# Split-precision fp32r products for the aggregation matmul, with hi/lo staging spread over ACT and Pool and the per-tile residual work moved one tile later

A Trainium2 kernel in raw Bass, reviewed for correctness before it was run.

## The reference

~~~python
import numpy as np
import jax
import jax.numpy as jnp
def _softmax(x, axis=-1):
    return jax.nn.softmax(x, axis=axis)
def _gelu(x):
    return jax.nn.gelu(x, approximate=True)
def _silu(x):
    return jax.nn.silu(x)
def _sigmoid(x):
    return jax.nn.sigmoid(x)
def _layernorm(x, axis=-1, eps=1e-05):
    m = jnp.mean(x, axis=axis, keepdims=True)
    v = jnp.var(x, axis=axis, keepdims=True)
    return (x - m) / jnp.sqrt(v + eps)
def _scatter_add(tgt, idx, src, axis=0):
    return tgt.at[idx].add(src)
def _segment_sum(src, seg, n):
    return jax.ops.segment_sum(src, seg, n)
kernel_name = 'mk_adj_resnorm_d1_adj_r2_c579a3'
def setup_inputs(seed: int=0):
    np.random.seed(seed)
    _w = jnp.asarray
    def _rec_inputs():
        import jax
        import jax.numpy as jnp
        _gk = jax.random.key(seed)
        x = -0.0002928 + 1 * jax.random.normal(jax.random.fold_in(_gk, 1), (4096, 256), jnp.float32)
        _a = jax.random.bernoulli(jax.random.fold_in(_gk, 2), 0.00195312, (4096, 4096))
        _a = jnp.logical_or(_a, jnp.swapaxes(_a, -1, -2))
        _a = jnp.logical_or(_a, jnp.eye(4096, dtype=bool))
        _af = _a.astype(jnp.float32)
        _af = _af * jax.random.uniform(jax.random.fold_in(_gk, 3), (4096, 4096), jnp.float32, 0.05, 5.41998)
        adj = _af
        return (x, adj)
    x, adj = _rec_inputs()
    def _L0_gnn_setup():
        import jax, jax.numpy as jnp
        import numpy as np
        N = 4096
        D = 256
        EPS = 1e-12
        key = jax.random.key(seed)
        k1, k2 = jax.random.split(key)
        cur = jax.random.normal(k1, (N, D), dtype=jnp.float32)
        incidence_m = jax.random.normal(k2, (N, N), dtype=jnp.float32)
        return {'cur': cur, 'incidence_m': incidence_m}
    _L0_gnn_all = _L0_gnn_setup()
    _L0_gnn_in = {k: v for k, v in _L0_gnn_all.items() if k in ()}
    del _L0_gnn_all
    return {'x': x, 'adj': adj}
def reference(x, adj):
    import jax
    import jax.numpy as jnp
    def _L0_gnn_ref(cur, incidence_m):
        import jax, jax.numpy as jnp
        import numpy as np
        N = 4096
        D = 256
        EPS = 1e-12
        mask = incidence_m > 0
        head = jax.lax.stop_gradient(mask.astype(incidence_m.dtype))
        head = head / jnp.maximum(jnp.sqrt(jnp.sum(head * head, axis=-1, keepdims=True)), EPS)
        inc = incidence_m + head
        edge_fea = inc @ cur
        edge_degree = jnp.sum(inc, axis=-1, keepdims=True)
        return edge_fea / edge_degree
    x = _layernorm(x + _L0_gnn_ref(x, adj), axis=-1)
    return x
_drawn_inputs = setup_inputs
def setup_inputs(seed=0):
    import zlib
    import numpy as np
    out = dict(_drawn_inputs(seed))
    spreads = {}
    factors = {}
    for name, (base, spread) in spreads.items():
        noise = np.random.default_rng([zlib.crc32(name.encode()), seed]).standard_normal(out[name].shape)
        drawn = base * np.exp(spread * noise) if base else spread * noise
        out[name] = jnp.asarray(drawn.astype(out[name].dtype))
    for name, factor in factors.items():
        out[name] = (out[name] * factor).astype(out[name].dtype)
    return out
~~~

## The kernel before

This version passed the check below.

~~~python
import concourse.bass as bass
from concourse import mybir
from contextlib import ExitStack
def gnn_resnorm_kernel(nc: bass.Bass, x: bass.AP, adj: bass.AP, out: bass.AP):
    fp32 = mybir.dt.float32
    bf16 = mybir.dt.bfloat16
    ALU = mybir.AluOpType
    ACT = mybir.ActivationFunctionType
    P = 128
    N, D = x.shape
    TILES = N // P
    SQ = 32
    G = P // SQ
    COLS = N // G
    B = COLS // SQ
    EPS = 1e-5
    SIGN_SCALE = 2.0 ** 60
    SIGN_BIAS = -2.0 ** -90
    SLOT = 16 * G
    adj_v = adj.rearrange("(t q r) (g c) -> t g r q c", q=G, r=SQ, g=G)
    x_v = x.rearrange("(g b j) d -> g j b d", g=G, j=SQ)
    x_rows = x.rearrange("(t p) d -> t p d", p=P)
    out_rows = out.rearrange("(t p) d -> t p d", p=P)
    ctx = ExitStack()
    with ctx:
        def sb(name, shape, dt):
            return ctx.enter_context(nc.sbuf_tensor(name, shape, dt))
        def pb(name, shape, dt):
            return ctx.enter_context(nc.psum_tensor(name, shape, dt))
        def sem(name):
            return ctx.enter_context(nc.semaphore(name))
        raw = sb("raw", [P, 2, G, COLS], fp32)
        inc = sb("inc", [P, G, COLS], fp32)
        incT = sb("incT", [P, 2, B, G, SQ], fp32)
        xk = sb("xk", [P, B, D], fp32)
        xres = sb("xres", [P, 2, D], fp32)
        sign_out = sb("sign_out", [P, 2, COLS], bf16)
        sign_sum = sb("sign_sum", [P, 2, G], fp32)
        count = sb("count", [P, 2, G], fp32)
        norm = sb("norm", [P, 2, G], fp32)
        deg_part = sb("deg_part", [P, 2, G], fp32)
        half = sb("half", [P, G], fp32)
        minus_half = sb("minus_half", [P, 1], fp32)
        sign_bias = sb("sign_bias", [P, 1], fp32)
        quad_sum = sb("quad_sum", [P, P], fp32)
        own_quarter = sb("own_quarter", [P, G], fp32)
        deg_pick = sb("deg_pick", [P, G], fp32)
        deg = sb("deg", [P, 1], fp32)
        rdeg = sb("rdeg", [P, 1], fp32)
        y = sb("y", [P, 2, D], fp32)
        stats = sb("stats", [P, 6], fp32)
        stats_seen = sb("stats_seen", [P, 1], fp32)
        mean_var = sb("mean_var", [P, 2, 2], fp32)
        var_eps = sb("var_eps", [P, 2], fp32)
        rstd = sb("rstd", [P, 2], fp32)
        result = sb("result", [P, 2, D], fp32)
        scaled = [pb(f"scaled{i}", [P, COLS], fp32) for i in range(2)]
        edge = [pb(f"edge{i}", [P, 512], fp32) for i in range(2)]
        count_ps = pb("count_ps", [P, 512], fp32)
        deg_ps = pb("deg_ps", [P, 512], fp32)
        raw_in = [[sem(f"raw_in{s}{q}") for q in range(G)] for s in range(2)]
        xk_in = sem("xk_in")
        xres_in = [sem(f"xres_in{s}") for s in range(2)]
        consts_ready = sem("consts_ready")
        const_step = sem("const_step")
        signs_ready = sem("signs_ready")
        count_summed = sem("count_summed")
        count_ready = sem("count_ready")
        norm_ready = sem("norm_ready")
        scaled_ready = sem("scaled_ready")
        inc_ready = sem("inc_ready")
        incT_ready = sem("incT_ready")
        edge_ready = sem("edge_ready")
        deg_summed = sem("deg_summed")
        dve_step = sem("dve_step")
        y_ready = sem("y_ready")
        var_ready = sem("var_ready")
        rstd_ready = sem("rstd_ready")
        result_ready = sem("result_ready")
        stored = [sem(f"stored{s}") for s in range(2)]
        block = ctx.enter_context(nc.Block())
        PAIRS = TILES // 2
        @block.sync
        def _(sp):
            def load_quarter(t, s, u, q, reuse):
                if reuse:
                    sp.wait_ge(inc_ready, G * t - 2 * G + q + 1)
                for g in range(G):
                    sp.dma_start(raw[SQ * g:SQ * (g + 1), s, q, :], adj_v[t, g, :, q, :]).then_inc(raw_in[s][q], 16)
            def load_residual(t, s, reuse):
                if reuse:
                    sp.wait_ge(y_ready, t - 1)
                sp.dma_start(xres[:, s, :], x_rows[t]).then_inc(xres_in[s], 16)
            def store(t, s):
                sp.wait_ge(result_ready, t + 1)
                sp.dma_start(out_rows[t], result[:, s, :]).then_inc(stored[s], 16)
            for s in range(2):
                for q in range(G):
                    load_quarter(s, s, 0, q, False)
                load_residual(s, s, False)
            with sp.Fori(1, PAIRS) as u:
                for s in range(2):
                    t = 2 * u + s
                    for q in range(G):
                        load_quarter(t, s, u, q, True)
                    store(t - 2, s)
                    load_residual(t, s, True)
            for s in range(2):
                store(TILES - 2 + s, s)
            for s in range(2):
                sp.wait_ge(stored[s], 16 * PAIRS)
        @block.scalar
        def _(act):
            act.wait_ge(consts_ready, 1)
            def sign_quarter(t, s, u, q, reuse):
                act.wait_ge(raw_in[s][q], (u + 1) * SLOT)
                if reuse or q >= 2:
                    act.wait_ge(signs_ready, G * t + q - 1)
                nc.scalar.activation(sign_out[:, q % 2, :], raw[:, s, q, :], ACT.Sign, scale=SIGN_SCALE,
                                     bias=sign_bias[:, 0:1], accum_out=sign_sum[:, s, q:q + 1]).then_inc(signs_ready, 1)
            def scale_quarter(t, s, q, reuse):
                if q == 0:
                    act.wait_ge(norm_ready, t + 1)
                if reuse or q >= 2:
                    act.wait_ge(inc_ready, G * t + q - 1)
                nc.scalar.mul(scaled[q % 2][:, :], raw[:, s, q, :], norm[:, s, q:q + 1]).then_inc(scaled_ready, 1)
            for g in range(G):
                act.dma_start(xk[SQ * g:SQ * (g + 1), :, :], x_v[g]).then_inc(xk_in, 16)
            for q in range(G):
                sign_quarter(0, 0, 0, q, False)
            def tile(t, s, u, u_next, reuse, more=True):
                for q in range(G):
                    scale_quarter(t, s, q, reuse)
                    if more:
                        sign_quarter(t + 1, 1 - s, u_next, q, True)
            tile(0, 0, 0, 0, False)
            tile(1, 1, 0, 1, True)
            with act.Fori(1, PAIRS - 1) as u:
                tile(2 * u, 0, u, u, True)
                tile(2 * u + 1, 1, u, u + 1, True)
            tile(TILES - 2, 0, PAIRS - 1, PAIRS - 1, True)
            tile(TILES - 1, 1, PAIRS - 1, PAIRS, True, more=False)
        @block.gpsimd
        def _(pool):
            nc.gpsimd.memset(quad_sum[:, :], 0.0).then_inc(const_step, 1)
            nc.gpsimd.memset(half[:, :], 0.5)
            nc.gpsimd.memset(minus_half[:, :], -0.5)
            nc.gpsimd.memset(sign_bias[:, :], SIGN_BIAS)
            nc.gpsimd.memset(own_quarter[:, :], 0.0).then_inc(const_step, 1)
            pool.wait_ge(const_step, 2)
            for g in range(G):
                v = quad_sum[:, :].rearrange("p (g j) -> p g j", g=G)
                nc.gpsimd.affine_select(out=v, in_=v, compare_op=ALU.not_equal, fill=0.5, base=-SQ * g,
                                        pattern=[[0, G], [-1, SQ]], channel_multiplier=1).then_inc(const_step, 1)
                pool.wait_ge(const_step, 3 + g)
            for g in range(G):
                last = nc.gpsimd.memset(own_quarter[SQ * g:SQ * (g + 1), g:g + 1], 2.0)
            last.then_inc(consts_ready, 1)
            def norm_of(t, s):
                pool.wait_ge(count_ready, t + 1)
                nc.gpsimd.tensor_tensor(norm[:, s, :], count[:, s, :], half[:, :], ALU.pow).then_inc(norm_ready, 1)
            def rstd_of(t, s):
                pool.wait_ge(var_ready, t + 1)
                nc.gpsimd.tensor_tensor(rstd[:, s:s + 1], var_eps[:, s:s + 1], minus_half[:, :],
                                        ALU.pow).then_inc(rstd_ready, 1)
            norm_of(0, 0)
            norm_of(1, 1)
            with pool.Fori(1, PAIRS) as u:
                for s in range(2):
                    t = 2 * u + s
                    rstd_of(t - 2, s)
                    norm_of(t, s)
            for s in range(2):
                rstd_of(TILES - 2 + s, s)
        @block.vector
        def _(dve):
            def count_of(t, s):
                dve.wait_ge(count_summed, t + 1)
                nc.vector.tensor_scalar(count[:, s, :], count_ps[:, 0:G], float(N // 2), 1.0,
                                        ALU.add, ALU.max).then_inc(count_ready, 1)
            def inc_quarter(t, s, q, reuse):
                if reuse:
                    dve.wait_ge(incT_ready, G * t - G + q + 1)
                dve.wait_ge(scaled_ready, G * t + q + 1)
                nc.vector.scalar_tensor_tensor(inc[:, q, :], raw[:, s, q, :], 0.0, scaled[q % 2][:, :],
                                               ALU.is_gt, ALU.add,
                                               accum_out=deg_part[:, s, q:q + 1]).then_inc(inc_ready, 1)
            def transpose_quarter(t, s, q, reuse):
                if reuse and q == 0:
                    dve.wait_ge(edge_ready, t - 1)
                dve.wait_ge(inc_ready, G * t + q + 1)
                nc.vector.transpose(incT[:, s, :, q, :],
                                    inc[:, q, :].rearrange("p (b j) -> p b j", j=SQ)).then_inc(incT_ready, 1)
            def residual(t, s, u):
                def step(ins, k):
                    ins.then_inc(dve_step, 1)
                    dve.wait_ge(dve_step, STEPS * t + k)
                dve.wait_ge(deg_summed, t + 1)
                step(nc.vector.scalar_tensor_tensor(deg_pick[:, :], deg_ps[:, 0:G], 1.0, own_quarter[:, :],
                                                    ALU.mult, ALU.mult, accum_out=deg[:, :]), 1)
                step(nc.vector.reciprocal(rdeg[:, :], deg[:, :]), 2)
                dve.wait_ge(xres_in[s], 16 * (u + 1))
                nc.vector.scalar_tensor_tensor(y[:, s, :], edge[s][:, 0:D], rdeg[:, :], xres[:, s, :],
                                               ALU.mult, ALU.add).then_inc(y_ready, 1)
                dve.wait_ge(y_ready, t + 1)
                step(nc.vector.bn_stats(stats[:, :], y[:, s, :]), 3)
                nc.vector.tensor_copy(stats_seen[:, :], stats[:, 0:1])
                step(nc.vector.bn_aggr(mean_var[:, s, :], stats[:, :]), 4)
                nc.vector.tensor_scalar(var_eps[:, s:s + 1], mean_var[:, s, 1:2], EPS, None,
                                        ALU.add).then_inc(var_ready, 1)
            def normalise(t, s, u, reuse):
                dve.wait_ge(rstd_ready, t + 1)
                if reuse:
                    dve.wait_ge(stored[s], 16 * u)
                nc.vector.tensor_scalar(result[:, s, :], y[:, s, :], mean_var[:, s, 0:1], rstd[:, s:s + 1],
                                        ALU.subtract, ALU.mult).then_inc(result_ready, 1)
            STEPS = 4
            count_of(0, 0)
            def tile(t, s, u, u_before, reuse, before=True, count_next=True, reuse_before=True, reuse_inc=True):
                inc_quarter(t, s, 0, reuse_inc)
                inc_quarter(t, s, 1, reuse_inc)
                transpose_quarter(t, s, 0, reuse)
                inc_quarter(t, s, 2, reuse_inc)
                transpose_quarter(t, s, 1, reuse)
                inc_quarter(t, s, 3, reuse_inc)
                if count_next:
                    count_of(t + 1, 1 - s)
                transpose_quarter(t, s, 2, reuse)
                transpose_quarter(t, s, 3, reuse)
                if before:
                    residual(t - 1, 1 - s, u_before)
                    normalise(t - 1, 1 - s, u_before, reuse_before)
            tile(0, 0, 0, 0, False, before=False, reuse_inc=False)
            tile(1, 1, 0, 0, False, reuse_before=False)
            tile(2, 0, 1, 0, True, reuse_before=False)
            tile(3, 1, 1, 1, True)
            with dve.Fori(2, PAIRS - 1) as u:
                tile(2 * u, 0, u, u - 1, True)
                tile(2 * u + 1, 1, u, u, True)
            tile(TILES - 2, 0, PAIRS - 1, PAIRS - 2, True)
            tile(TILES - 1, 1, PAIRS - 1, PAIRS - 1, True, count_next=False)
            residual(TILES - 1, 1, PAIRS - 1)
            normalise(TILES - 1, 1, PAIRS - 1, True)
        @block.tensor
        def _(pe):
            def sum_counts(t, s, reuse):
                pe.wait_ge(signs_ready, G * t + G)
                if reuse:
                    pe.wait_ge(count_ready, t)
                nc.tensor.matmul(count_ps[:, 0:G], quad_sum[:, :], sign_sum[:, s, :],
                                 start=True, stop=True).then_inc(count_summed, 1)
            def products(t, s, b0, b1, reuse=False):
                if b0 == 0:
                    pe.wait_ge(incT_ready, G * t + G)
                    if reuse:
                        pe.wait_ge(y_ready, t - 1)
                for b in range(b0, b1):
                    last = nc.tensor.matmul(edge[s][:, 0:D], incT[:, s, b, :, :].rearrange("p q j -> p (q j)"),
                                            xk[:, b, :], start=(b == 0), stop=(b == B - 1))
                if b1 == B:
                    last.then_inc(edge_ready, 1)
            def sum_degrees(t, s, reuse):
                if reuse:
                    pe.wait_ge(dve_step, 4 * t - 3)
                nc.tensor.matmul(deg_ps[:, 0:G], quad_sum[:, :], deg_part[:, s, :],
                                 start=True, stop=True).then_inc(deg_summed, 1)
            pe.wait_ge(consts_ready, 1)
            sum_counts(0, 0, False)
            sum_counts(1, 1, True)
            pe.wait_ge(xk_in, 16 * G)
            def tile(t, s, reuse, counts=True, first=False):
                products(t, s, 0, B // 2, reuse)
                if counts:
                    sum_counts(t + 2, s, True)
                products(t, s, B // 2, B)
                sum_degrees(t, s, not first)
            tile(0, 0, False, first=True)
            tile(1, 1, False)
            with pe.Fori(1, PAIRS - 1) as u:
                for s in range(2):
                    tile(2 * u + s, s, True)
            tile(TILES - 2, 0, True, counts=False)
            tile(TILES - 1, 1, True, counts=False)
_INS = ["x", "adj"]
def kernel(**inputs):
    import numpy as _np
    import concourse.bacc as _bacc
    from concourse import mybir as _mybir
    from concourse.bass_utils import run_bass_kernel_spmd as _run
    nc = _bacc.Bacc("TRN2", target_bir_lowering=False, num_devices=1)
    arrays, args = {}, []
    for name in _INS:
        a = _np.ascontiguousarray(inputs[name])
        arrays[f"in_{name}_dram"] = a
        args.append(nc.dram_tensor(f"in_{name}_dram", a.shape, _mybir.dt.from_np(a.dtype), kind="ExternalInput").ap())
    shape = inputs["x"].shape
    args.append(nc.dram_tensor("out_0_dram", shape, _mybir.dt.float32, kind="ExternalOutput").ap())
    gnn_resnorm_kernel(nc, *args)
    r = _run(nc, [arrays], core_ids=[0])
    return r.results[0]["out_0_dram"]
~~~

## The change

The change replaces the fp32 aggregation matmul by fp32r matmuls over a high and a low part of both operands, so that accuracy stays close to fp32 at a lower TensorE cost. ACT and Pool round the transposed quarters to `inc_hi`, Pool subtracts to get `inc_lo`, and x is split once at the start through a staging area borrowed from `incT`. One 512-column matmul gives hi·hi and hi·lo, and a second adds lo·hi to the upper half. Residual and normalise now run two tiles behind, so the longer chain of round, subtract and multiply does not stall VectorE.

~~~diff
--- before.py
+++ after.py
@@ -2,8 +2,9 @@
 from concourse import mybir
 from contextlib import ExitStack
 def gnn_resnorm_kernel(nc: bass.Bass, x: bass.AP, adj: bass.AP, out: bass.AP):
     fp32 = mybir.dt.float32
+    fp32r = mybir.dt.float32r
     bf16 = mybir.dt.bfloat16
     ALU = mybir.AluOpType
     ACT = mybir.ActivationFunctionType
     P = 128
@@ -30,12 +31,14 @@
         def sem(name):
             return ctx.enter_context(nc.semaphore(name))
         raw = sb("raw", [P, 2, G, COLS], fp32)
         inc = sb("inc", [P, G, COLS], fp32)
-        incT = sb("incT", [P, 2, B, G, SQ], fp32)
-        xk = sb("xk", [P, B, D], fp32)
+        incT = sb("incT", [P, G, B, SQ], fp32)
+        inc_hi = sb("inc_hi", [P, 2, B, G, SQ], fp32r)
+        inc_lo = sb("inc_lo", [P, 2, B, G, SQ], fp32r)
+        x_split = sb("x_split", [P, B, 2, D], fp32r)
         xres = sb("xres", [P, 2, D], fp32)
-        sign_out = sb("sign_out", [P, 2, COLS], bf16)
+        sign_out = sb("sign_out", [P, COLS], bf16)
         sign_sum = sb("sign_sum", [P, 2, G], fp32)
         count = sb("count", [P, 2, G], fp32)
         norm = sb("norm", [P, 2, G], fp32)
         deg_part = sb("deg_part", [P, 2, G], fp32)
@@ -46,8 +49,9 @@
         own_quarter = sb("own_quarter", [P, G], fp32)
         deg_pick = sb("deg_pick", [P, G], fp32)
         deg = sb("deg", [P, 1], fp32)
         rdeg = sb("rdeg", [P, 1], fp32)
+        y_main = sb("y_main", [P, D], fp32)
         y = sb("y", [P, 2, D], fp32)
         stats = sb("stats", [P, 6], fp32)
         stats_seen = sb("stats_seen", [P, 1], fp32)
         mean_var = sb("mean_var", [P, 2, 2], fp32)
@@ -58,9 +62,11 @@
         edge = [pb(f"edge{i}", [P, 512], fp32) for i in range(2)]
         count_ps = pb("count_ps", [P, 512], fp32)
         deg_ps = pb("deg_ps", [P, 512], fp32)
         raw_in = [[sem(f"raw_in{s}{q}") for q in range(G)] for s in range(2)]
-        xk_in = sem("xk_in")
+        x_in = [sem(f"x_in{i}") for i in range(2)]
+        x_hi_ready = sem("x_hi_ready")
+        x_lo_ready = sem("x_lo_ready")
         xres_in = [sem(f"xres_in{s}") for s in range(2)]
         consts_ready = sem("consts_ready")
         const_step = sem("const_step")
         signs_ready = sem("signs_ready")
@@ -69,8 +75,11 @@
         norm_ready = sem("norm_ready")
         scaled_ready = sem("scaled_ready")
         inc_ready = sem("inc_ready")
         incT_ready = sem("incT_ready")
+        hi_ready = sem("hi_ready")
+        hi_pool_ready = sem("hi_pool_ready")
+        lo_ready = sem("lo_ready")
         edge_ready = sem("edge_ready")
         deg_summed = sem("deg_summed")
         dve_step = sem("dve_step")
         y_ready = sem("y_ready")
@@ -79,11 +88,19 @@
         result_ready = sem("result_ready")
         stored = [sem(f"stored{s}") for s in range(2)]
         block = ctx.enter_context(nc.Block())
         PAIRS = TILES // 2
+        XB = B // 8
+        X_CHUNKS = B // XB
+        ACT_HI = 2
+        STEPS = 5
+        def x_stage(c):
+            return incT[:, 2 + c % 2, :, :].rearrange("p b j -> p (b j)").rearrange("p (b d) -> p b d", d=D)
+        def hi_of(s, q):
+            return inc_hi[:, s, :, q, :]
         @block.sync
         def _(sp):
-            def load_quarter(t, s, u, q, reuse):
+            def load_quarter(t, s, q, reuse):
                 if reuse:
                     sp.wait_ge(inc_ready, G * t - 2 * G + q + 1)
                 for g in range(G):
                     sp.dma_start(raw[SQ * g:SQ * (g + 1), s, q, :], adj_v[t, g, :, q, :]).then_inc(raw_in[s][q], 16)
@@ -95,52 +112,72 @@
                 sp.wait_ge(result_ready, t + 1)
                 sp.dma_start(out_rows[t], result[:, s, :]).then_inc(stored[s], 16)
             for s in range(2):
                 for q in range(G):
-                    load_quarter(s, s, 0, q, False)
+                    load_quarter(s, s, q, False)
+            for s in range(2):
+                for q in range(G):
+                    load_quarter(2 + s, s, q, True)
                 load_residual(s, s, False)
-            with sp.Fori(1, PAIRS) as u:
+            with sp.Fori(2, PAIRS) as u:
                 for s in range(2):
                     t = 2 * u + s
                     for q in range(G):
-                        load_quarter(t, s, u, q, True)
-                    store(t - 2, s)
-                    load_residual(t, s, True)
+                        load_quarter(t, s, q, True)
+                    store(t - 4, s)
+                    load_residual(t - 2, s, True)
+            for s in range(2):
+                store(TILES - 4 + s, s)
+                load_residual(TILES - 2 + s, s, True)
             for s in range(2):
                 store(TILES - 2 + s, s)
             for s in range(2):
                 sp.wait_ge(stored[s], 16 * PAIRS)
         @block.scalar
         def _(act):
-            act.wait_ge(consts_ready, 1)
-            def sign_quarter(t, s, u, q, reuse):
+            for c in range(X_CHUNKS):
+                if c >= 2:
+                    act.wait_ge(x_lo_ready, c - 1)
+                for g in range(G):
+                    act.dma_start(x_stage(c)[SQ * g:SQ * (g + 1)],
+                                  x_v[g, :, XB * c:XB * (c + 1), :]).then_inc(x_in[c % 2], 16)
+            def sign_quarter(t, s, u, q, first=False):
                 act.wait_ge(raw_in[s][q], (u + 1) * SLOT)
-                if reuse or q >= 2:
-                    act.wait_ge(signs_ready, G * t + q - 1)
-                nc.scalar.activation(sign_out[:, q % 2, :], raw[:, s, q, :], ACT.Sign, scale=SIGN_SCALE,
+                if not first:
+                    act.wait_ge(signs_ready, G * t + q)
+                nc.scalar.activation(sign_out[:, :], raw[:, s, q, :], ACT.Sign, scale=SIGN_SCALE,
                                      bias=sign_bias[:, 0:1], accum_out=sign_sum[:, s, q:q + 1]).then_inc(signs_ready, 1)
             def scale_quarter(t, s, q, reuse):
                 if q == 0:
                     act.wait_ge(norm_ready, t + 1)
                 if reuse or q >= 2:
                     act.wait_ge(inc_ready, G * t + q - 1)
                 nc.scalar.mul(scaled[q % 2][:, :], raw[:, s, q, :], norm[:, s, q:q + 1]).then_inc(scaled_ready, 1)
-            for g in range(G):
-                act.dma_start(xk[SQ * g:SQ * (g + 1), :, :], x_v[g]).then_inc(xk_in, 16)
+            def round_quarter(t, s, q, reuse):
+                if reuse:
+                    act.wait_ge(edge_ready, t - 1)
+                act.wait_ge(incT_ready, G * t + q + 1)
+                nc.scalar.copy(hi_of(s, q), incT[:, q, :, :]).then_inc(hi_ready, 1)
+            act.wait_ge(consts_ready, 1)
             for q in range(G):
-                sign_quarter(0, 0, 0, q, False)
-            def tile(t, s, u, u_next, reuse, more=True):
-                for q in range(G):
-                    scale_quarter(t, s, q, reuse)
-                    if more:
-                        sign_quarter(t + 1, 1 - s, u_next, q, True)
-            tile(0, 0, 0, 0, False)
-            tile(1, 1, 0, 1, True)
+                sign_quarter(0, 0, 0, q, first=(q == 0))
+            def tile(t, s, u_next, reuse_scaled=True, reuse_hi=True, more=True):
+                order = ["t0", "s0", "t1", "s1", "s2", "t2", "s3", "h0", "t3", "h1"]
+                for step in order:
+                    q = int(step[1])
+                    if step[0] == "t":
+                        scale_quarter(t, s, q, reuse_scaled)
+                    elif step[0] == "h":
+                        round_quarter(t, s, q, reuse_hi)
+                    elif more:
+                        sign_quarter(t + 1, 1 - s, u_next, q)
+            tile(0, 0, 0, reuse_scaled=False, reuse_hi=False)
+            tile(1, 1, 1, reuse_hi=False)
             with act.Fori(1, PAIRS - 1) as u:
-                tile(2 * u, 0, u, u, True)
-                tile(2 * u + 1, 1, u, u + 1, True)
-            tile(TILES - 2, 0, PAIRS - 1, PAIRS - 1, True)
-            tile(TILES - 1, 1, PAIRS - 1, PAIRS, True, more=False)
+                tile(2 * u, 0, u)
+                tile(2 * u + 1, 1, u + 1)
+            tile(TILES - 2, 0, PAIRS - 1)
+            tile(TILES - 1, 1, PAIRS, more=False)
         @block.gpsimd
         def _(pool):
             nc.gpsimd.memset(quad_sum[:, :], 0.0).then_inc(const_step, 1)
             nc.gpsimd.memset(half[:, :], 0.5)
@@ -162,19 +199,50 @@
             def rstd_of(t, s):
                 pool.wait_ge(var_ready, t + 1)
                 nc.gpsimd.tensor_tensor(rstd[:, s:s + 1], var_eps[:, s:s + 1], minus_half[:, :],
                                         ALU.pow).then_inc(rstd_ready, 1)
+            def round_quarter(t, s, q, reuse):
+                if reuse:
+                    pool.wait_ge(edge_ready, t - 1)
+                pool.wait_ge(incT_ready, G * t + q + 1)
+                nc.gpsimd.tensor_copy(hi_of(s, q), incT[:, q, :, :]).then_inc(hi_pool_ready, 1)
+            def low_quarter(t, s, q):
+                if q < ACT_HI:
+                    pool.wait_ge(hi_ready, ACT_HI * t + q + 1)
+                else:
+                    pool.wait_ge(hi_pool_ready, (G - ACT_HI) * t + q - ACT_HI + 1)
+                nc.gpsimd.tensor_tensor(inc_lo[:, s, :, q, :], incT[:, q, :, :], hi_of(s, q).bitcast(fp32),
+                                        ALU.subtract).then_inc(lo_ready, 1)
             norm_of(0, 0)
-            norm_of(1, 1)
-            with pool.Fori(1, PAIRS) as u:
-                for s in range(2):
-                    t = 2 * u + s
+            def tile(t, s, reuse=True, more=True):
+                low_quarter(t, s, 0)
+                if reuse:
                     rstd_of(t - 2, s)
-                    norm_of(t, s)
+                low_quarter(t, s, 1)
+                round_quarter(t, s, 2, reuse)
+                if more:
+                    norm_of(t + 1, 1 - s)
+                low_quarter(t, s, 2)
+                round_quarter(t, s, 3, reuse)
+                low_quarter(t, s, 3)
+            tile(0, 0, reuse=False)
+            tile(1, 1, reuse=False)
+            with pool.Fori(1, PAIRS - 1) as u:
+                tile(2 * u, 0)
+                tile(2 * u + 1, 1)
+            tile(TILES - 2, 0)
+            tile(TILES - 1, 1, more=False)
             for s in range(2):
                 rstd_of(TILES - 2 + s, s)
         @block.vector
         def _(dve):
+            for c in range(X_CHUNKS):
+                dve.wait_ge(x_in[c % 2], SLOT * (c // 2 + 1))
+                hi = x_split[:, XB * c:XB * (c + 1), 0, :]
+                nc.vector.tensor_copy(hi, x_stage(c)).then_inc(x_hi_ready, 1)
+                dve.wait_ge(x_hi_ready, c + 1)
+                nc.vector.tensor_tensor(x_split[:, XB * c:XB * (c + 1), 1, :], x_stage(c), hi.bitcast(fp32),
+                                        ALU.subtract).then_inc(x_lo_ready, 1)
             def count_of(t, s):
                 dve.wait_ge(count_summed, t + 1)
                 nc.vector.tensor_scalar(count[:, s, :], count_ps[:, 0:G], float(N // 2), 1.0,
                                         ALU.add, ALU.max).then_inc(count_ready, 1)
@@ -185,13 +253,14 @@
                 nc.vector.scalar_tensor_tensor(inc[:, q, :], raw[:, s, q, :], 0.0, scaled[q % 2][:, :],
                                                ALU.is_gt, ALU.add,
                                                accum_out=deg_part[:, s, q:q + 1]).then_inc(inc_ready, 1)
             def transpose_quarter(t, s, q, reuse):
-                if reuse and q == 0:
-                    dve.wait_ge(edge_ready, t - 1)
+                if reuse:
+                    dve.wait_ge(lo_ready, G * t - G + q + 1)
+                elif q == 2:
+                    dve.wait_ge(x_lo_ready, X_CHUNKS)
                 dve.wait_ge(inc_ready, G * t + q + 1)
-                nc.vector.transpose(incT[:, s, :, q, :],
-                                    inc[:, q, :].rearrange("p (b j) -> p b j", j=SQ)).then_inc(incT_ready, 1)
+                nc.vector.transpose(incT[:, q, :, :].rearrange("p b j -> p (b j)"), inc[:, q, :]).then_inc(incT_ready, 1)
             def residual(t, s, u):
                 def step(ins, k):
                     ins.then_inc(dve_step, 1)
                     dve.wait_ge(dve_step, STEPS * t + k)
@@ -199,49 +268,52 @@
                 step(nc.vector.scalar_tensor_tensor(deg_pick[:, :], deg_ps[:, 0:G], 1.0, own_quarter[:, :],
                                                     ALU.mult, ALU.mult, accum_out=deg[:, :]), 1)
                 step(nc.vector.reciprocal(rdeg[:, :], deg[:, :]), 2)
                 dve.wait_ge(xres_in[s], 16 * (u + 1))
-                nc.vector.scalar_tensor_tensor(y[:, s, :], edge[s][:, 0:D], rdeg[:, :], xres[:, s, :],
+                step(nc.vector.scalar_tensor_tensor(y_main[:, :], edge[s][:, D:2 * D], rdeg[:, :], xres[:, s, :],
+                                                    ALU.mult, ALU.add), 3)
+                nc.vector.scalar_tensor_tensor(y[:, s, :], edge[s][:, 0:D], rdeg[:, :], y_main[:, :],
                                                ALU.mult, ALU.add).then_inc(y_ready, 1)
                 dve.wait_ge(y_ready, t + 1)
-                step(nc.vector.bn_stats(stats[:, :], y[:, s, :]), 3)
+                step(nc.vector.bn_stats(stats[:, :], y[:, s, :]), 4)
                 nc.vector.tensor_copy(stats_seen[:, :], stats[:, 0:1])
-                step(nc.vector.bn_aggr(mean_var[:, s, :], stats[:, :]), 4)
+                step(nc.vector.bn_aggr(mean_var[:, s, :], stats[:, :]), 5)
                 nc.vector.tensor_scalar(var_eps[:, s:s + 1], mean_var[:, s, 1:2], EPS, None,
                                         ALU.add).then_inc(var_ready, 1)
             def normalise(t, s, u, reuse):
                 dve.wait_ge(rstd_ready, t + 1)
                 if reuse:
                     dve.wait_ge(stored[s], 16 * u)
                 nc.vector.tensor_scalar(result[:, s, :], y[:, s, :], mean_var[:, s, 0:1], rstd[:, s:s + 1],
                                         ALU.subtract, ALU.mult).then_inc(result_ready, 1)
-            STEPS = 4
             count_of(0, 0)
-            def tile(t, s, u, u_before, reuse, before=True, count_next=True, reuse_before=True, reuse_inc=True):
-                inc_quarter(t, s, 0, reuse_inc)
-                inc_quarter(t, s, 1, reuse_inc)
+            def tile(t, s, u_before, reuse=True, before=True, reuse_before=True, more=True):
+                inc_quarter(t, s, 0, reuse)
+                inc_quarter(t, s, 1, reuse)
                 transpose_quarter(t, s, 0, reuse)
-                inc_quarter(t, s, 2, reuse_inc)
+                inc_quarter(t, s, 2, reuse)
                 transpose_quarter(t, s, 1, reuse)
-                inc_quarter(t, s, 3, reuse_inc)
-                if count_next:
+                if before:
+                    residual(t - 2, s, u_before)
+                inc_quarter(t, s, 3, reuse)
+                transpose_quarter(t, s, 2, reuse)
+                if more:
                     count_of(t + 1, 1 - s)
-                transpose_quarter(t, s, 2, reuse)
                 transpose_quarter(t, s, 3, reuse)
                 if before:
-                    residual(t - 1, 1 - s, u_before)
-                    normalise(t - 1, 1 - s, u_before, reuse_before)
-            tile(0, 0, 0, 0, False, before=False, reuse_inc=False)
-            tile(1, 1, 0, 0, False, reuse_before=False)
-            tile(2, 0, 1, 0, True, reuse_before=False)
-            tile(3, 1, 1, 1, True)
+                    normalise(t - 2, s, u_before, reuse_before)
+            tile(0, 0, 0, reuse=False, before=False)
+            tile(1, 1, 0, before=False)
+            tile(2, 0, 0, reuse_before=False)
+            tile(3, 1, 0, reuse_before=False)
             with dve.Fori(2, PAIRS - 1) as u:
-                tile(2 * u, 0, u, u - 1, True)
-                tile(2 * u + 1, 1, u, u, True)
-            tile(TILES - 2, 0, PAIRS - 1, PAIRS - 2, True)
-            tile(TILES - 1, 1, PAIRS - 1, PAIRS - 1, True, count_next=False)
-            residual(TILES - 1, 1, PAIRS - 1)
-            normalise(TILES - 1, 1, PAIRS - 1, True)
+                tile(2 * u, 0, u - 1)
+                tile(2 * u + 1, 1, u - 1)
+            tile(TILES - 2, 0, PAIRS - 2)
+            tile(TILES - 1, 1, PAIRS - 2, more=False)
+            for s in range(2):
+                residual(TILES - 2 + s, s, PAIRS - 1)
+                normalise(TILES - 2 + s, s, PAIRS - 1, True)
         @block.tensor
         def _(pe):
             def sum_counts(t, s, reuse):
                 pe.wait_ge(signs_ready, G * t + G)
@@ -250,38 +322,41 @@
                 nc.tensor.matmul(count_ps[:, 0:G], quad_sum[:, :], sign_sum[:, s, :],
                                  start=True, stop=True).then_inc(count_summed, 1)
             def products(t, s, b0, b1, reuse=False):
                 if b0 == 0:
-                    pe.wait_ge(incT_ready, G * t + G)
+                    pe.wait_ge(lo_ready, G * t + G)
                     if reuse:
                         pe.wait_ge(y_ready, t - 1)
                 for b in range(b0, b1):
-                    last = nc.tensor.matmul(edge[s][:, 0:D], incT[:, s, b, :, :].rearrange("p q j -> p (q j)"),
-                                            xk[:, b, :], start=(b == 0), stop=(b == B - 1))
+                    nc.tensor.matmul(edge[s][:, :], inc_hi[:, s, b, :, :].rearrange("p q j -> p (q j)"),
+                                     x_split[:, b, :, :].rearrange("p h d -> p (h d)"), start=(b == 0), stop=False)
+                    last = nc.tensor.matmul(edge[s][:, D:2 * D], inc_lo[:, s, b, :, :].rearrange("p q j -> p (q j)"),
+                                            x_split[:, b, 0, :], start=False, stop=(b == B - 1))
                 if b1 == B:
                     last.then_inc(edge_ready, 1)
             def sum_degrees(t, s, reuse):
                 if reuse:
-                    pe.wait_ge(dve_step, 4 * t - 3)
+                    pe.wait_ge(dve_step, STEPS * t - STEPS + 1)
                 nc.tensor.matmul(deg_ps[:, 0:G], quad_sum[:, :], deg_part[:, s, :],
                                  start=True, stop=True).then_inc(deg_summed, 1)
             pe.wait_ge(consts_ready, 1)
             sum_counts(0, 0, False)
             sum_counts(1, 1, True)
-            pe.wait_ge(xk_in, 16 * G)
-            def tile(t, s, reuse, counts=True, first=False):
-                products(t, s, 0, B // 2, reuse)
+            pe.wait_ge(x_lo_ready, X_CHUNKS)
+            MID = B // 2
+            def tile(t, s, reuse=True, counts=True, first=False):
+                products(t, s, 0, MID, reuse)
                 if counts:
                     sum_counts(t + 2, s, True)
-                products(t, s, B // 2, B)
+                products(t, s, MID, B)
                 sum_degrees(t, s, not first)
-            tile(0, 0, False, first=True)
-            tile(1, 1, False)
+            tile(0, 0, reuse=False, first=True)
+            tile(1, 1, reuse=False)
             with pe.Fori(1, PAIRS - 1) as u:
                 for s in range(2):
-                    tile(2 * u + s, s, True)
-            tile(TILES - 2, 0, True, counts=False)
-            tile(TILES - 1, 1, True, counts=False)
+                    tile(2 * u + s, s)
+            tile(TILES - 2, 0, counts=False)
+            tile(TILES - 1, 1, counts=False)
 _INS = ["x", "adj"]
 def kernel(**inputs):
     import numpy as _np
     import concourse.bacc as _bacc
~~~

## The check

The check is the build for the chip, then a run in the instruction-level simulator with its race detector on. The run must end, and the outputs must be finite and agree with the reference within bounds. The ways it can end:

A. it passes
B. a data race: two accesses to the same memory (SBUF, PSUM or DRAM) that nothing orders, a PSUM bank conflict among them
C. a semaphore race: a wait that different increments can meet, or an increment or clear that is not ordered with a wait and can change what the wait sees
D. deadlock or hang: instructions wait on each other for ever, whether the build finds the cycle, the simulator stops, or the run times out
E. NaN or inf turns up in an output or on the way
F. wrong values: finite, but they differ from the reference by more than the check allows
G. a read of memory that was never written or still holds another tile's data, or an access out of bounds
H. the build refuses the kernel: no space, an operand or instruction that the hardware rules do not allow, or a check of the builder such as low-precision accumulation
I. the chip stops the program with an error

## The review, before the run

Sizes: 32 tiles, G = 4, COLS = 1024, B = 32.

**Space.** The large SBUF tensors take 32+16+16+32+32+64 = 192 KiB per partition. The rest is about 10 KiB, so roughly 202 KiB, under the 208 KiB or so that the Trainium skill's SBUF page gives as usable. PSUM is 4 + 2 + 1 + 1 = 8 banks, as before.

**x staging.** Each chunk adds 4·16 = 64 to `x_in[c % 2]`, and DVE waits `SLOT * (c // 2 + 1)`. ACT refills only after `x_lo_ready >= c - 1`, which is chunk c-2 consumed. Quarters 2 and 3 of `incT` are first transposed after `x_lo_ready >= 8`. Safe.

**incT, inc_hi, inc_lo.**
- `transpose_quarter` waits `lo_ready >= 4(t-1)+q+1`. The low subtract follows the rounding, so both readers are finished.
- ACT and Pool rounding wait `edge_ready >= t-1`, so the products of t-2 are done with the slot.
- `inc_lo` quarters 0 and 1 inherit that order through `hi_ready`.
- PE waits `lo_ready >= 4t+4`, which covers the hi writes too.

**Layout and numerics.** The flattened transpose streams the same 32×32 blocks. The hi and lo parts keep the (b, q, j) order that the stationary operand reads. The first matmul with `start` covers all 512 columns, so the lo matmul adds onto set bits. Each residual instruction has at most one PSUM input.

**Other buffers.**
- `raw` reload waits for inc of t-2. `scaled` waits `4t+q-1`. `sign_out` is single, and each sign waits for all earlier ones.
- `sign_sum` is reused only after `norm_ready`, which follows `sum_counts`.
- `edge` is rewritten after `y_ready >= t-1`, `deg_ps` after `dve_step >= 5(t-1)+1`.
- `xres` and `result` counts match 16 stores per slot. `y_main` is ordered by step 3 and the `y_ready` wait.

**Progress.** DVE `residual(t-2)` needs PE tile t-2, which needs Pool tile t-2 and the signs of t from ACT tile t-1. SP stores t-4 after loading t, and DVE tile t-2 needs no later load. No cycle found.

**deg_part deserves the least trust.** It has two slots. DVE writes `deg_part[:, s, q:q+1]` as the accumulator output of `inc_quarter(t, s, q)`, and PE reads all of `deg_part[:, s, :]` in `sum_degrees(t)`. Slot s is written again by `inc_quarter(t+2, s, …)`, which has no wait of its own for that read.

Before the change, `residual(t)` ran at the end of DVE tile t+1. Its `dve.wait_ge(deg_summed, t + 1)` therefore protected the slot before tile t+2 began. Now tile t+2 runs inc 0, inc 1, transpose 0, inc 2, transpose 1, and only then `residual(t - 2, s, u_before)`. Quarters 0, 1 and 2 overwrite the slot before that wait. Only quarter 3 is covered.

Taking t = 0, other paths from `sum_degrees(0)` to `inc_quarter(2, 0, 0)`:
- That inc waits `incT_ready >= 5` and `scaled_ready >= 9`.
- `scaled_ready` 9 needs `norm_ready >= 3`, then `count_ready >= 3`, then `count_summed >= 3`. The last is `sum_counts(2)`, issued in the middle of PE tile 0.
- After it PE still has `products(t, s, MID, B)`, 32 matmuls, and only then `sum_degrees(0)`.
- ACT tile 1 has `reuse_hi=False`, so it adds no edge wait. In the steady state `round_quarter(t+1)` waits only `edge_ready >= t`, which is products of t-1.
- `deg_summed` is waited on only by `residual`. `dve_step` runs from DVE to PE.

So the DVE write of columns 0 to 2 and the PE read are unordered on every slot reuse. A late PE would also sum the wrong tile's degrees, giving finite wrong rows. A detector that follows semaphore order should report the write-after-read at `inc_quarter(2, 0, 0)` whatever the timing.

Remaining doubts are fp32r outputs on Pool, and columns 0:D of `edge`, whose own matmuls never carry `stop`.

Chances: A 7%, B 81%, C 2%, D 2%, E 1%, F 3%, G 1%, H 3%, I 0%.

Forecast: B.

## The result

The version failed with a data race.

~~~text
RaceCondition: Single-core race (core 0)
WRITE(deg_part) without proper synchronization with prior op READ(deg_part) which is PE instruction #68, but this WRITE is only synchronized with PE instructions through #35.
Prior Instruction I-1332 :  PE Matmult out=[dt.float32@deg_ps_set:[[512, 128], [1, 4]]] in=[dt.float32@deg_part_set:[[8, 128], [1, 4]], dt.float32@quad_sum_set:[[128, 128], [1, 128]]] start_tensor_calc=True stop_tensor_calc=True tile_size=(128, 128) tile_position=(0, 0)  update:S[deg_summed]++1
Current Instruction I-872 : DVE TensorScalarPtr wait:S[scaled_ready]>=9 out=[dt.float32@inc_set:[[4096, 128], [1, 1024]], dt.float32@deg_part_set:[[8, 128], [1, 1]]] in=[dt.float32@raw_set:[[8192, 128], [1, 1024]], 0, dt.float32@scaled0_set:[[1024, 128], [1, 1024]]] op0=AluOpType.is_gt reverse0=False op1=AluOpType.add reverse1=False apply_transpose=False is_tensor_scalar_addr=False is_scalar_tensor_tensor=True is_tensor_tensor_scan=False negate_second_output=False  update:S[inc_ready]++1
~~~

## The repair

A later version passed the same check. Against the failing version:

~~~diff
--- before.py
+++ after.py
@@ -43,6 +43,7 @@
         norm = sb("norm", [P, 2, G], fp32)
         deg_part = sb("deg_part", [P, 2, G], fp32)
         half = sb("half", [P, G], fp32)
+        quarter = sb("quarter", [P, 1], fp32)
         minus_half = sb("minus_half", [P, 1], fp32)
         sign_bias = sb("sign_bias", [P, 1], fp32)
         quad_sum = sb("quad_sum", [P, P], fp32)
@@ -204,7 +205,8 @@
                 if reuse:
                     pool.wait_ge(edge_ready, t - 1)
                 pool.wait_ge(incT_ready, G * t + q + 1)
-                nc.gpsimd.tensor_copy(hi_of(s, q), incT[:, q, :, :]).then_inc(hi_pool_ready, 1)
+                nc.gpsimd.tensor_tensor(quarter[:, :], half[:, 0:1], half[:, 0:1], ALU.mult)
+                nc.gpsimd.tensor_scalar(hi_of(s, q), incT[:, q, :, :], 1.0, 1.0, ALU.mult, ALU.mult).then_inc(hi_pool_ready, 1)
             def low_quarter(t, s, q):
                 if q < ACT_HI:
                     pool.wait_ge(hi_ready, ACT_HI * t + q + 1)
@@ -246,9 +248,11 @@
                 dve.wait_ge(count_summed, t + 1)
                 nc.vector.tensor_scalar(count[:, s, :], count_ps[:, 0:G], float(N // 2), 1.0,
                                         ALU.add, ALU.max).then_inc(count_ready, 1)
-            def inc_quarter(t, s, q, reuse):
+            def inc_quarter(t, s, q, reuse, reuse_deg):
                 if reuse:
                     dve.wait_ge(incT_ready, G * t - G + q + 1)
+                if reuse_deg and q == 0:
+                    dve.wait_ge(deg_summed, t - 1)
                 dve.wait_ge(scaled_ready, G * t + q + 1)
                 nc.vector.scalar_tensor_tensor(inc[:, q, :], raw[:, s, q, :], 0.0, scaled[q % 2][:, :],
                                                ALU.is_gt, ALU.add,
@@ -268,6 +272,7 @@
                 step(nc.vector.scalar_tensor_tensor(deg_pick[:, :], deg_ps[:, 0:G], 1.0, own_quarter[:, :],
                                                     ALU.mult, ALU.mult, accum_out=deg[:, :]), 1)
                 step(nc.vector.reciprocal(rdeg[:, :], deg[:, :]), 2)
+                dve.wait_ge(edge_ready, t + 1)
                 dve.wait_ge(xres_in[s], 16 * (u + 1))
                 step(nc.vector.scalar_tensor_tensor(y_main[:, :], edge[s][:, D:2 * D], rdeg[:, :], xres[:, s, :],
                                                     ALU.mult, ALU.add), 3)
@@ -287,14 +292,14 @@
                                         ALU.subtract, ALU.mult).then_inc(result_ready, 1)
             count_of(0, 0)
             def tile(t, s, u_before, reuse=True, before=True, reuse_before=True, more=True):
-                inc_quarter(t, s, 0, reuse)
-                inc_quarter(t, s, 1, reuse)
+                inc_quarter(t, s, 0, reuse, before)
+                inc_quarter(t, s, 1, reuse, before)
                 transpose_quarter(t, s, 0, reuse)
-                inc_quarter(t, s, 2, reuse)
+                inc_quarter(t, s, 2, reuse, before)
                 transpose_quarter(t, s, 1, reuse)
                 if before:
                     residual(t - 2, s, u_before)
-                inc_quarter(t, s, 3, reuse)
+                inc_quarter(t, s, 3, reuse, before)
                 transpose_quarter(t, s, 2, reuse)
                 if more:
                     count_of(t + 1, 1 - s)
@@ -342,13 +347,15 @@
             sum_counts(0, 0, False)
             sum_counts(1, 1, True)
             pe.wait_ge(x_lo_ready, X_CHUNKS)
-            MID = B // 2
+            COUNTS_AT = B // 2
+            DEGREES_AT = COUNTS_AT + 4
             def tile(t, s, reuse=True, counts=True, first=False):
-                products(t, s, 0, MID, reuse)
+                products(t, s, 0, COUNTS_AT, reuse)
                 if counts:
                     sum_counts(t + 2, s, True)
-                products(t, s, MID, B)
+                products(t, s, COUNTS_AT, DEGREES_AT)
                 sum_degrees(t, s, not first)
+                products(t, s, DEGREES_AT, B)
             tile(0, 0, reuse=False, first=True)
             tile(1, 1, reuse=False)
             with pe.Fori(1, PAIRS - 1) as u:
~~~

## Which parts matter

Each of these was run through the same check:

- only the part of the repair at lines 46 to 46 (from `minus_half = sb("minus_half", [P, 1], fp32)`) of the failing version: failed with a data race, as before
- only the part of the repair at lines 271 to 271 (from `dve.wait_ge(xres_in[s], 16 * (u + 1))`) of the failing version: failed with a data race, as before
- the repair without its part at lines 207 to 207 (from `nc.gpsimd.tensor_copy(hi_of(s, q), incT[:, q, :, :]).then_inc(hi_pool_`) of the failing version: passed the check
- the repair without its part at lines 271 to 271 (from `dve.wait_ge(xres_in[s], 16 * (u + 1))`) of the failing version: failed with a data race ("PsumBankConflict: PSUM bank conflict (core 0): DVE READ(edge0) and the earlier PE WRITE(edge0) both use PSUM bank 4, partitions 0-31, and nothing orders them: the earlier instruction is PE instruction #68 and engine DVE is only synchronized with PE instructions through #44. Two engines may not access one 2048-byte PSUM bank within the same 32-partition quadrant at the same time, reads included and whether or not their bytes overlap (here partitions 0-127 on PE and 0-127 on DVE): the bank is one single-ported RAM per partition and the hardware does not ar")

## Why

**The fault.** `deg_part` has two slots. DVE fills slot s as the accumulator output of `inc_quarter`, through `accum_out=deg_part[:, s, q:q + 1]`. PE reads the whole slot in `sum_degrees`, through `deg_part[:, s, :]`. Tile t+2 reuses the slot of tile t.

`inc_quarter` has no wait for that read. In the version before, `residual(t - 1, ...)` ran in DVE tile t after all four of its quarters, and its `dve.wait_ge(deg_summed, t + 1)` put `sum_degrees(t - 1)` ahead of tile t+1, which rewrites the same slot. The change runs `residual(t - 2, s, u_before)` in tile t instead, after `inc_quarter` 0, 1 and 2. Those three writes now precede the only wait on `deg_summed`. Quarter 3 is still behind it.

**The message.**
- `scaled_ready>=9` is `G * t + q + 1` with t = 2, q = 0, so the write is `inc_quarter(2, 0, 0)`.
- On PE, counting matmuls, the two early `sum_counts` are #1 and #2, and the 32 matmuls of blocks 0 to 15 are #3 to #34.
- `sum_counts(2)` is #35, blocks 16 to 31 are #36 to #67, and `sum_degrees(0)` is #68.
- DVE reaches #35 because `count_of(2, 0)` in DVE tile 1 waits `count_summed >= 3`. Nothing carries it to #68.

The counts match the tool's #68 and "only synchronized with PE instructions through #35".

**What removes it.** The repair adds `dve.wait_ge(deg_summed, t - 1)` at q == 0, enabled by `before`, so from tile 2 on. It needs `sum_degrees(t - 2)`, the last reader of the slot. `deg_summed` is incremented only by those matmuls, and DVE waits in program order, so quarters 1 to 3 are covered too. By reading, this is a cure.

**What goes with it.** The repair also moves `sum_degrees` to block 20 (`DEGREES_AT = COUNTS_AT + 4`). By reading, this lets `deg_summed` come earlier and does not itself order the write. After the move, `deg_summed` no longer implies that all products are done. The added `dve.wait_ge(edge_ready, t + 1)` restores that order before `edge` is read.

The run without that line fails on a different buffer: PE #68 against #44. In the new order `sum_degrees(0)` is #44 (2 + 32 + 1 + 8 + 1) and the last product of tile 0 is #68. In the failing version the products preceded `sum_degrees`, so the old wait covered them. That line alone left the original race in place.

**What is unrelated.** The Pool change from `tensor_copy` to `tensor_tensor` plus `tensor_scalar` plays no part: the repair without it passed. The `quarter` tensor alone failed as before and only serves that change.

**Not settled.** No run isolates the `deg_summed` wait from the move. A smaller repair, by reading, is that wait alone, with `sum_degrees` left after all products; not run. The move without the wait is also not run, and by reading it would still race.

## On a chip

It could do harm: if PE reaches `sum_degrees(0)` late, columns already overwritten by tile 2 are summed and the affected rows are divided by a wrong but finite degree. The Trainium skill's architecture overview says the engines are independent and that unsynchronised access to the same memory is a real hazard. Whether the timing would hit on silicon is not shown.

## The review in hindsight

The review was right in both letter and place. The deciding step was comparing where the `deg_summed` wait stood in DVE program order before and after the move: "Quarters 0, 1 and 2 overwrite the slot before that wait. Only quarter 3 is covered." It then looked for any other path and ended at `sum_counts(2)`, which is the #35 in the message, and it named `inc_quarter(2, 0, 0)`, the reported write.

It took the longer route through `scaled_ready`, `norm_ready` and `count_ready`. DVE also waits on `count_summed` directly in `count_of`. Both end at the same PE matmul, so nothing changes.

One small gap: it stated what orders the rewriting of `edge` but not what orders the read of `edge` in `residual`. That read was safe only because `sum_degrees` followed all products on PE. The run of the repair without the `edge_ready` wait shows how much rested on it. Of its leftover doubts, the Pool `tensor_copy` to fp32r is closed, as far as this check goes, by the repair passing without that part, and the missing `stop` on columns 0:D of `edge` is closed to the same extent by the repair, which keeps it and passes.

## What to carry to other kernels

When a consumer stage moves later in a software pipeline, list every buffer that its waits were protecting by accident. Here a wait on `deg_summed` meant for reading `deg_ps` also guarded the reuse of `deg_part`, and moving it after the first writes of the tile opened a write-after-read race. Do the same for moves on the producer side: once `sum_degrees` was issued before the last products, `deg_summed` no longer vouched for `edge`, and a wait on `edge_ready` was needed.
